# A change to a kernel

A Trainium2 kernel in raw Bass. Each change is traced through the code before it is run; then its result is given, and at the end why.

## The inputs

From the reference program:

~~~python
kernel_name = 'mk_flamingo_gated_d1_seqx_r4_9ecc74'
~~~

The reference program's inputs, by name, type and shape:

~~~text
x: float32 [16, 128, 512]
ctx_2048: float32 [16, 128, 512]
g_xattn: float32 [1]
g_ffn: float32 [1]
L0_xattn_Wq: float32 [128, 128]
L0_xattn_bq: float32 [128]
L0_xattn_Wk: float32 [128, 128]
L0_xattn_bk: float32 [128]
L0_xattn_Wv: float32 [128, 128]
L0_xattn_bv: float32 [128]
L0_xattn_Wo: float32 [128, 128]
L0_xattn_bo: float32 [128]
L0_ffn_gate_up_packed: int32 [2816, 64]
L0_ffn_gate_up_scales: float16 [4, 2816]
L0_ffn_down_packed: int32 [512, 176]
L0_ffn_down_scales: float16 [11, 512]
~~~

## The kernel

This version passes the check below. Parts that the changes do not touch are left out, as marked.

~~~python
from contextlib import ExitStack
import numpy as np
import concourse.bass as bass
from concourse import mybir
ALU = mybir.AluOpType
ACT = mybir.ActivationFunctionType
AXIS_X = mybir.AxisListType.X
F32 = mybir.dt.float32
F32R = mybir.dt.float32r
BF16 = mybir.dt.bfloat16
F16 = mybir.dt.float16
FP8E3 = mybir.dt.float8e3
U32 = mybir.dt.uint32
P = 128
B = 16
T = 512
HEADS = 8
KC = P // HEADS
ROT = KC // 2
KT = T // P
INNER = 1408
IT = INNER // P
GU = 2 * INNER // P
LN_EPS = 1e-5
RMS_EPS = 1e-6
SCORE_SCALE = KC ** -0.5
STACK = 64
PARTS = 3
MAX_ROW = P - 1
OFF = -200.0
QUAD = 4
GROUP = 4
GU_WORDS, DN_WORDS = GU * T // 8, KT * INNER // 8
WORDS = GU_WORDS + DN_WORDS
PIECES = (slice(0, GU_WORDS // 2), slice(GU_WORDS // 2, GU_WORDS), slice(GU_WORDS, WORDS))
UNITS = 4
RING = 3
TILES = HEADS * KT
PER_SLOT = TILES // (UNITS * QUAD)
HALF_LOADS = 10
SPLIT_STORES = 2
def score_tiles(unit, slot):
    ahead, n = (2, 0) if unit == UNITS - 1 else (1, unit + 1)
    first = (n * QUAD + slot) * PER_SLOT
    return ahead, list(range(first, first + PER_SLOT))
def bank_before(at, n):
    return at - (RING if n >= RING else TILES - max(m for m in range(TILES) if m % RING == n) + n)
def turn_of(b, p):
    return b // 2 if isinstance(b, int) else (b - p) // 2
def attend(nc, d, keep):
    with ExitStack() as ctx:
        sb = lambda name, shape, dt: ctx.enter_context(nc.sbuf_tensor(name, shape, dt))
        ps = lambda name, shape, dt: ctx.enter_context(nc.psum_tensor(name, shape, dt))
        sem = lambda name: ctx.enter_context(nc.semaphore(name))
        two = range(2)
# ... lines 56 to 66 left out
        stats = [sb(f"stats{p}", [P, 6], F32) for p in two]
        moments = [sb(f"moments{p}", [P, 2], F32) for p in two]
        rstd = [sb(f"rstd{p}", [P, 2], F32) for p in two]
        proj = [sb(f"proj{p}", [P, 2, T], F32) for p in two]
        swap = [sb(f"swap{p}", [P, T], F32) for p in two]
        split = [sb(f"split{p}", [P, 2, 2, T], F32R) for p in two]
        q_stack = [sb(f"q_stack{p}", [P, HEADS, T], F32R) for p in two]
        k_stack = [sb(f"k_stack{p}", [P, HEADS // 2, T], F32R) for p in two]
        v_ones = [sb(f"v_ones{p}", [P, KT, HEADS, 2 * KC], F32) for p in two]
        x_res = [sb(f"x_res{p}", [P, T], F32) for p in two]
        probs = [sb(f"probs{p}", [P, QUAD, 2, T], F32) for p in two]
        row_max = [sb(f"row_max{p}", [P, HEADS, KT], F32) for p in two]
        neg_max = [sb(f"neg_max{p}", [HEADS * KT, P], F32R) for p in two]
        sums_of = sb("pv_sb", [P, T], F32)
        scale_of = sb("scale_of", [P, T], F32)
        heads_out = sb("heads_out", [P, T], F32)
        quad_out1 = sb("quad_out1", [P, T], F32)
        other_rows = sb("other_rows", [P, 2], F32)
        attn = sb("attn", [P, T], F32)
        wo = sb("wo", [P, P], F32)
        bias_o, gate_bias = sb("bias_o", [P, 1], F32), sb("gate_bias", [P, 1], F32)
        gate_in = sb("gate_in", [P, 2], F32)
# ... lines 89 to 98 left out
        misc_ps = ps("misc_ps", [P, T], F32)
# ... lines 100 to 126 left out
        heads = sem("heads1")
        rests = sem("rests1")
        stored = [sem(f"stored{p}") for p in two]
        v_ready = sem("v_ready")
        half_in = [[sem(f"half_in{p}{h}") for h in two] for p in two]
        x_in = [sem(f"x_in{p}") for p in two]
        scored = sem("scored")
        maxed = sem("maxed")
        max_turned = sem("max_turned")
        max_neg = sem("max_neg")
        max_in = [sem(f"max_in{p}") for p in two]
        st_done = sem("st_done")
        expd = sem("expd")
        pv_done = sem("pv_done")
        pv_out = sem("pv_out")
        passed = sem("passed")
        sums_up = sem("sums_up")
        logs = sem("logs")
        inverses = sem("inverses")
        quad_up = sem("quad_up")
        quad_done = sem("quad_done")
        mixed = sem("mixed")
        attn_ok = sem("attn_ok")
        x_ok = sem("x_ok")
        x_stored = [sem(f"x_stored{p}") for p in two]
        v_cols = [slice(q * KC, (q + 1) * KC) for q in two]
        spread = [[(1 - q) * KC + i % KC for i in range(2 * KC)] for q in two]
        partner = [(i // ROT) * ROT + (i + ROT // 2) % ROT for i in range(32)]
        WEIGHTS, CONSTS, BLANKS = 16 * 3, 16 * 8, 4
        CONSTS_BIAS, CONSTS_ONES, CONSTS_ALL = 5, 7, 8
        half = IT // 2
        parts_of_values = [(vals, rows, part_of, piece, odd) for odd in two for vals, rows, part_of, piece in (
            (keep["gu_vals"], slice(0, half), IT, 0), (keep["gu_vals"], slice(half, IT), IT, 0),
            (keep["gu_vals"], slice(IT, IT + half), IT, 1), (keep["gu_vals"], slice(IT + half, GU), IT, 1),
            (keep["dn_vals"], slice(0, KT // 2), KT, 2), (keep["dn_vals"], slice(KT // 2, KT), KT, 2))]
        starting = lambda b, n: isinstance(b, int) and b < n
        with nc.Block() as block:
            def load_inputs(sp, b, p):
                sp.dma_start(xt[p][:], d["x"][bass.ds(b, 1)].rearrange("a p t -> (a p) t")).then_inc(loaded[p], 16)
                sp.dma_start(ct[p][:], d["ctx"][bass.ds(b, 1)].rearrange("a p t -> (a p) t")).then_inc(loaded[p], 16)
            def load_cv(sp, b):
                sp.dma_start(cv[:], d["ctx"][bass.ds(b, 1)].rearrange("a p t -> (a p) t")).then_inc(cv_in, 16)
            def store_split(sp, b, p):
                sp.wait_ge(rests, 2 * b + 2)
                for w in two:
                    rows = keep["qk_dram"][bass.ds(b, 1), :, :, w * ROT:(w + 1) * ROT].rearrange("a q h c s t -> (a q h) c (s t)")
                    sp.dma_start(rows, split[p][:, w].bitcast(F32).rearrange("p s t -> p (s t)")).then_inc(stored[p], 16)
            def load_half(sp, b, p, h):
                sp.wait_ge(stored[p], turn_of(b, p) * 16 * SPLIT_STORES + 16 * SPLIT_STORES)
                slots = slice(2 * h, 2 * h + 2)
                both = slice(0, 2 * KC)
                for stack, which, parts in ((q_stack, 0, ((0, 1, both), (2 * KC, 1, slice(0, 2 * KC, 2)))),
# ... lines 179 to 181 left out
                    for odd in two:
                        for row, step, take in parts:
                            n = len(range(2 * KC)[take])
                            at = STACK * odd + row
                            rows = stack[p][at:at + (n - 1) * step + 1:step, :, :].bitcast(F32)
                            if which == 0:
                                rows = rows.rearrange("c (j two) t -> c j two t", two=2)[:, :, odd, :]
                            sp.dma_start(rows[:, slots, :], src[odd, take, slots, :]).then_inc(half_in[p][h], 16)
            def load_max(sp, b, p):
                sp.wait_ge(max_neg, b + 1)
                sp.dma_start(q_stack[p][MAX_ROW:MAX_ROW + 1, :, :].bitcast(F32).rearrange("a h t -> a (h t)"),
                             neg_max[p][:].bitcast(F32)).then_inc(max_in[p], 16)
            def load_x(sp, b, p):
                sp.dma_start(x_res[p][:], d["x"][bass.ds(b, 1)].rearrange("a p t -> (a p) t")).then_inc(x_in[p], 16)
            def store_x(sp, b, p):
                sp.wait_ge(x_ok, b + 1)
                sp.dma_start(keep["x_dram"][bass.ds(b, 1)].rearrange("a p t -> (a p) t"), x_res[p][:]).then_inc(x_stored[p], 16)
            def sync_step(sp, b, p, left):
                if left and not starting(b, 1):
                    sp.wait_ge(st_done, b * TILES)
                    load_half(sp, b + 1, 1 - p, 1)
                if left:
                    sp.wait_ge(v_done, b + 1)
                    load_cv(sp, b + 1)
                if left >= 4:
                    sp.wait_ge(pass_done, b + 3)
                    load_inputs(sp, b + 4, p)
                if not starting(b, 2):
                    store_x(sp, b - 2, p)
                if left >= 2:
                    sp.wait_ge(st_done, b * TILES + TILES // 2)
                    load_half(sp, b + 2, p, 0)
                if left >= 3:
                    store_split(sp, b + 3, 1 - p)
                if not starting(b, 2):
                    sp.wait_ge(x_stored[p], turn_of(b, p) * 16)
                    load_x(sp, b, p)
                if left:
                    load_max(sp, b + 1, 1 - p)
            @block.sync
            def _(sp):
# ... lines 223 to 237 left out
                for n in range(2):
                    rows = slice(n * INNER, (n + 1) * INNER)
                    sp.dma_start(packed[:, PIECES[n]].rearrange("p (t w) -> p t w", t=IT),
                                 d["gate_up_packed"][rows, :].rearrange("(t p) w -> p t w", p=P)).then_inc(packed_in[n], 16)
                sp.dma_start(packed[:, PIECES[2]].rearrange("p (t w) -> p t w", t=KT),
                             d["down_packed"].rearrange("(t p) w -> p t w", p=P)).then_inc(packed_in[2], 16)
# ... lines 244 to 256 left out
                for b in two:
                    sync_step(sp, b, b, B - 1 - b)
                with sp.Fori(1, B // 2 - 2) as i:
                    for p in two:
                        sync_step(sp, i * 2 + p, p, 4)
                for b in range(B - 4, B):
                    sync_step(sp, b, b % 2, B - 1 - b)
                for b in (B - 2, B - 1):
                    store_x(sp, b, b % 2)
                for p in two:
                    sp.wait_ge(x_stored[p], 16 * (B // 2))
            def project_rot(pe, n, p, out):
                pe.wait_ge(normed, n + 1)
                pe.wait_ge(loaded[p], turn_of(n, p) * 32 + 32)
                for rows, w, x in ((halves[0], wq, xn), (halves[1], wk, ct)):
                    last = nc.tensor.matmul(out[rows], w[:, halves[0]], x[p][:], start=True, stop=True)
                last.then_inc(rot_done, 1)
            def project_pass(pe, n, p, out):
                for rows, w, x in ((halves[0], wq, xn), (halves[1], wk, ct)):
                    last = nc.tensor.matmul(out[rows], w[:, halves[1]], x[p][:], start=True, stop=True)
                last.then_inc(pass_done, 1)
            def project_v(pe, b):
                pe.wait_ge(cv_in, b * 16 + 16)
                for k in range(KT):
                    last = nc.tensor.matmul(misc_ps[:, k * P:(k + 1) * P], cv[:, k * P:(k + 1) * P], wv[:], start=True, stop=True)
                last.then_inc(v_done, 1)
            def score(pe, b, p, tiles):
                rows = slice(0, MAX_ROW)
                for n in tiles:
                    head, qt = n // KT, n % KT
                    at = b * TILES + n
                    if n % (TILES // 2) == 0:
                        pe.wait_ge(half_in[p][n // (TILES // 2)], turn_of(b, p) * 16 * HALF_LOADS + 16 * HALF_LOADS)
                    if not (starting(b, 1) and n < RING):
                        pe.wait_ge(maxed, bank_before(at, n) + 1)
                    nc.tensor.matmul(s_ps[n % RING][:], q_stack[p][rows, head, qt * P:(qt + 1) * P],
                                     k_stack[p][rows, head // 2, :], start=True, stop=True).then_inc(scored, 1)
            def turn_max(pe, b, p):
                pe.wait_ge(maxed, b * TILES + TILES)
                pe.wait_ge(v_ready, b + 1)
                nc.tensor.transpose(misc_ps[0:HEADS * KT, 0:P], row_max[p][:].rearrange("p h k -> p (h k)"),
                                    keep["ident"][:]).then_inc(max_turned, 1)
# ... lines 299 to 313 left out
            def mix(pe, b):
                pe.wait_ge(quad_done, b * 2 + 2)
                nc.tensor.matmul(misc_ps[:], wo[:], heads_out[:], start=True, stop=True).then_inc(mixed, 1)
            def misc_free(pe, b):
                if starting(b, 2):
                    pe.wait_ge(max_neg, b + 1)
                else:
                    pe.wait_ge(attn_ok, b - 1)
            def tensor_step(pe, b, p, left):
                for unit in range(UNITS):
                    for slot in range(QUAD):
                        ahead, tiles = score_tiles(unit, slot)
                        if ahead > left:
                            tiles = []
                        score(pe, b + ahead, (p + ahead) % 2, tiles[:1])
                        if unit == 0 and slot == 0:
                            pe.wait_ge(max_in[p], turn_of(b, p) * 16 + 16)
                        head = (unit // 2) * QUAD + slot
                        for k in range(2):
                            n = 2 * (unit * QUAD + slot) + k
                            if not (starting(b, 1) and n < RING):
                                pe.wait_ge(expd, bank_before(b * TILES + n, n) + 1)
                            kt = 2 * (unit % 2) + k
                            nc.tensor.matmul(st_ps[n % RING][:], k_stack[p][:, head // 2, kt * P:(kt + 1) * P],
                                             q_stack[p][:, head, :], start=True, stop=True).then_inc(st_done, 1)
                        score(pe, b + ahead, (p + ahead) % 2, tiles[1:])
                        if unit == UNITS - 1 and slot == 0 and left:
# ... lines 341 to 357 left out
                        if unit == 3 and slot == 2 and not starting(b, 1):
                            if left:
                                pe.wait_ge(max_neg, b + 2)
                            else:
                                misc_free(pe, b)
                            mix(pe, b - 1)
            @block.tensor
            def _(pe):
# ... lines 366 to 373 left out
                pe.wait_ge(scales_f32, 2)
                nc.tensor.transpose(pv_ps[:, 0:KT * GU], gu_sc32[:], keep["ident"][0:KT * GU, 0:KT * GU]).then_inc(scales_t, 1)
                nc.tensor.transpose(pv_ps[:, KT * GU:KT * GU + IT * KT], dn_sc32[:],
                                    keep["ident"][0:IT * KT, 0:IT * KT]).then_inc(scales_t, 1)
# ... lines 378 to 393 left out
            def inverse_dev(act, n, p):
                act.wait_ge(stat, n * 2 + 2)
                nc.scalar.activation(rstd[p][:, 0:1], moments[p][:, 1:2], ACT.Ln, bias=eps[:]).then_inc(var_log, 1)
                act.wait_ge(var_log, n + 1)
                nc.scalar.activation(rstd[p][:, 1:2], rstd[p][:, 0:1], ACT.Exp, scale=-0.5).then_inc(dev, 1)
            def bias_rot(act, n, p, rot_ps):
                act.wait_ge(rot_done, n + 1)
                nc.scalar.activation(proj[p][:, 0], rot_ps, ACT.Identity, bias=bias[:, 0:1], scale=scale[:]).then_inc(biased, 1)
            def bias_pass(act, n, p, pass_ps):
                act.wait_ge(pass_done, n + 1)
                if not starting(n, 2):
                    act.wait_ge(rests, n * 2 - 3)
                nc.scalar.activation(proj[p][:, 1], pass_ps, ACT.Identity, bias=bias[:, 1:2], scale=scale[:]).then_inc(biased, 1)
            def head_pass(act, n, p, pass_ps):
                if not starting(n, 2):
                    act.wait_ge(stored[p], turn_of(n, p) * 16 * SPLIT_STORES)
                nc.scalar.activation(split[p][:, 1, 0], pass_ps, ACT.Identity, bias=bias[:, 1:2], scale=scale[:]).then_inc(heads, 1)
            def head_rot(act, n, p):
                act.wait_ge(rotated, n + 1)
                nc.scalar.activation(split[p][:, 0, 0], swap[p][:], ACT.Copy).then_inc(heads, 1)
            def quad_out(act, b, quad):
                act.wait_ge(pv_done, b * UNITS + 2 * quad + 2)
                if not (starting(b, 1) and quad == 0):
                    act.wait_ge(quad_done, b * 2 + quad)
                nc.scalar.activation(sums_of[:], pv_ps[:], ACT.Copy).then_inc(pv_out, 1)
            def quad_inverse(act, b, quad):
                act.wait_ge(sums_up, b * 2 + quad + 1)
                nc.scalar.activation(scale_of[:], scale_of[:], ACT.Ln).then_inc(logs, 1)
                act.wait_ge(logs, b * 2 + quad + 1)
                nc.scalar.activation(scale_of[:], scale_of[:], ACT.Exp, bias=other_rows[:, quad:quad + 1], scale=-1.0).then_inc(inverses, 1)
            def gate(act, b):
                act.wait_ge(mixed, b + 1)
                if not starting(b, 1):
                    act.wait_ge(x_ok, b)
                nc.scalar.activation(attn[:], misc_ps[:], ACT.Identity, bias=gate_bias[:], scale=keep["gates"][:, 0:1]).then_inc(attn_ok, 1)
# ... lines 429 to 486 left out
            def statistics(dve, n, p):
                dve.wait_ge(loaded[p], turn_of(n, p) * 32 + 32)
                nc.vector.bn_stats(stats[p][:], xt[p][:]).then_inc(stat, 1)
                dve.wait_ge(stat, n * 2 + 1)
                dve.sem_inc(passed, 1)
                nc.vector.bn_aggr(moments[p][:], stats[p][:]).then_inc(stat, 1)
            def normalise(dve, n, p):
                dve.wait_ge(dev, n + 1)
                if not starting(n, 2):
                    dve.wait_ge(pass_done, n - 1)
                nc.vector.tensor_scalar(xn[p][:], xt[p][:], moments[p][:, 0:1], rstd[p][:, 1:2], ALU.subtract,
                                        ALU.mult).then_inc(normed, 1)
            def find_partners(dve, n, p):
                dve.wait_ge(biased, n * 2 + 1)
                if not starting(n, 2):
                    dve.wait_ge(rests, n * 2 - 2)
                dve.sem_inc(passed, 1)
                nc.vector.stream_shuffle(swap[p][:], proj[p][:, 0], partner).then_inc(swapped, 1)
            def take_v(dve, b, p):
                dve.wait_ge(v_done, b + 1)
                if not starting(b, 2):
                    dve.wait_ge(pv_done, b * UNITS - UNITS)
                for q in two:
                    quad = slice(q * QUAD, (q + 1) * QUAD)
                    last = nc.vector.tensor_tensor(
                        v_ones[p][:, :, quad, v_cols[q]], misc_ps[:].rearrange("p (k h c) -> p k h c", k=KT, c=KC)[:, :, quad, :],
                        bias_v[:].rearrange("p (h c) -> p h c", c=KC)[:, quad, :].unsqueeze(1).to_broadcast([P, KT, QUAD, KC]),
                        ALU.add)
                last.then_inc(v_ready, 1)
            def maxima(dve, b, p, tiles):
                for n in tiles:
                    head, qt = n // KT, n % KT
                    dve.wait_ge(scored, b * TILES + n + 1)
                    if n == 0 and not starting(b, 2):
                        dve.wait_ge(max_turned, b - 1)
                    nc.vector.tensor_reduce(row_max[p][:, head, qt:qt + 1], s_ps[n % RING][:], AXIS_X,
                                            ALU.max).then_inc(maxed, 1)
            def negate(dve, b, p):
                dve.wait_ge(max_turned, b + 1)
                if not starting(b, 2):
                    dve.wait_ge(max_in[p], turn_of(b, p) * 16)
                nc.vector.tensor_scalar(neg_max[p][:], misc_ps[0:HEADS * KT, 0:P], -1.0, None, ALU.mult).then_inc(max_neg, 1)
            def quad_sums(dve, b, quad):
                dve.wait_ge(pv_out, b * 2 + quad + 1)
                dve.sem_inc(passed, 1)
                nc.vector.stream_shuffle(scale_of[:], sums_of[:], spread[quad]).then_inc(sums_up, 1)
            def nibble_values(dve, n):
                vals, rows, part_of, piece, odd = parts_of_values[n]
                by = (part_a, part_b)[odd][:, PIECES[piece]].bitcast(FP8E3).rearrange("p (t c) -> p t c", t=part_of)
                first = rows.start - (IT if piece == 1 else 0)
                nc.vector.tensor_copy(vals[:, rows, odd, :], by[:, first:first + rows.stop - rows.start, :]).then_inc(vals_ok, 1)
            def vector_step(dve, b, p, left):
                for unit in range(UNITS):
# ... lines 540 to 559 left out
            def _(dve):
# ... lines 561 to 566 left out
                for column in two:
                    nc.vector.tensor_scalar(bias[:, column:column + 1], bias[:, column:column + 1], scale[:], None,
                                            ALU.mult).then_inc(consts, 1)
                for p in two:
                    nc.vector.memset(v_ones[p][:], 1.0).then_inc(consts, 1)
# ... lines 572 to 583 left out
                dve.wait_ge(gated, 1)
                nc.vector.tensor_tensor(gate_bias[:], bias_o[:], keep["gates"][:, 0:1], ALU.mult).then_inc(consts, 1)
                for n, w in enumerate(PIECES):
                    dve.wait_ge(packed_in[n], 16)
# ... lines 588 to 594 left out
                    nc.vector.tensor_tensor(part_a[:, w], part_a[:, w], sign[:, w], ALU.bitwise_or).then_inc(bits, 1)
                    nc.vector.tensor_scalar(packed[:, w], packed[:, w], 0x80808080, None, ALU.bitwise_and).then_inc(bits, 1)
                    dve.wait_ge(bits, 6 * n + 5)
                    nc.vector.tensor_tensor(part_b[:, w], part_b[:, w], packed[:, w], ALU.bitwise_or).then_inc(bits, 1)
                dve.wait_ge(scales_t, 2)
                nc.vector.tensor_copy(keep["gu_sc"][:].rearrange("p g t -> p (g t)"), pv_ps[:, 0:KT * GU]).then_inc(scales_ok, 1)
                nc.vector.tensor_copy(keep["dn_sc"][:].rearrange("p g t -> p (g t)"), pv_ps[:, KT * GU:KT * GU + IT * KT]).then_inc(scales_ok, 1)
                maxima(dve, 0, 0, range(TILES))
                negate(dve, 0, 0)
# ... lines 604 to 612 left out
            def rotate(pool, n, p):
                pool.wait_ge(swapped, n + 1)
                nc.gpsimd.tensor_tensor(proj[p][:, 0], proj[p][:, 0], cos[:], ALU.mult).then_inc(cosine, 1)
                nc.gpsimd.tensor_tensor(swap[p][:], swap[p][:], sin[:], ALU.mult).then_inc(sine, 1)
                pool.wait_ge(cosine, n + 1)
                pool.wait_ge(sine, n + 1)
                nc.gpsimd.tensor_tensor(swap[p][:], swap[p][:], proj[p][:, 0], ALU.add).then_inc(rotated, 1)
            def rest_pass(pool, n, p):
                pool.wait_ge(heads, n * 2 + 1)
                nc.gpsimd.tensor_tensor(split[p][:, 1, 1], proj[p][:, 1], split[p][:, 1, 0].bitcast(F32),
                                        ALU.subtract).then_inc(rests, 1)
            def rest_rot(pool, n, p):
                pool.wait_ge(heads, n * 2 + 2)
                nc.gpsimd.tensor_tensor(split[p][:, 0, 1], swap[p][:], split[p][:, 0, 0].bitcast(F32),
                                        ALU.subtract).then_inc(rests, 1)
            def quad_scale(pool, b, quad):
                pool.wait_ge(inverses, b * 2 + quad + 1)
                if quad == 0:
                    if not starting(b, 1):
                        pool.wait_ge(mixed, b)
                    nc.gpsimd.tensor_tensor(heads_out[:], sums_of[:], scale_of[:], ALU.mult).then_inc(quad_done, 1)
                else:
                    nc.gpsimd.tensor_tensor(quad_out1[:], sums_of[:], scale_of[:], ALU.mult).then_inc(quad_up, 1)
                    pool.wait_ge(quad_up, b + 1)
                    pool.wait_ge(quad_done, b * 2 + 1)
                    nc.gpsimd.tensor_tensor(heads_out[:], heads_out[:], quad_out1[:], ALU.add).then_inc(quad_done, 1)
            def residual(pool, b, p):
                pool.wait_ge(x_in[p], turn_of(b, p) * 16 + 16)
                pool.wait_ge(attn_ok, b + 1)
                nc.gpsimd.tensor_tensor(x_res[p][:], x_res[p][:], attn[:], ALU.add).then_inc(x_ok, 1)
            def pool_step(pool, b, p, left):
                if not starting(b, 2):
                    residual(pool, b - 2, p)
                if left >= 3:
                    rotate(pool, b + 3, 1 - p)
                    rest_pass(pool, b + 3, 1 - p)
                if not starting(b, 1):
                    quad_scale(pool, b - 1, 1)
                if left >= 3:
                    rest_rot(pool, b + 3, 1 - p)
                quad_scale(pool, b, 0)
            @block.gpsimd
            def _(pool):
                for tile in q_stack:
                    nc.gpsimd.memset(tile[:].bitcast(F32), 0.0).then_inc(blank, 1)
                for tile in k_stack:
                    nc.gpsimd.memset(tile[:].bitcast(F32), 1.0).then_inc(blank, 1)
                pool.wait_ge(const_in, CONSTS)
                for n in range(3):
# ... lines 662 to 674 left out
AHEAD = 4
TILES_W = GU + KT * -(-IT // KT)
def feed_forward(nc, d, keep):
    with ExitStack() as ctx:
        sb = lambda name, shape, dt: ctx.enter_context(nc.sbuf_tensor(name, shape, dt))
        ps = lambda name, shape, dt: ctx.enter_context(nc.psum_tensor(name, shape, dt))
        sem = lambda name: ctx.enter_context(nc.semaphore(name))
        two = range(2)
        groups = B // GROUP
        ORDER = [k for bank in ((IT - 2) % 2, (IT - 1) % 2) for k in (2 * bank, 2 * bank + 1)]
        xg = [sb(f"xg{p}", [P, GROUP, T], F32) for p in two]
# ... lines 686 to 693 left out
        silu = [sb(f"silu{p}", [P, T], F32) for p in two]
        hidden = [sb(f"hidden{p}", [P, T], F32) for p in two]
# ... lines 696 to 699 left out
        y_out = sb("y_out", [P, GROUP, T], F32)
# ... lines 701 to 709 left out
        heads = sem("heads3")
        rests = sem("rests3")
        gu_done = sem("gu_done")
        silu_ok = sem("silu_ok")
        hid_ok = sem("hid_ok")
        h_heads = sem("h_heads")
        h_rests = sem("h_rests")
        h_bf16s = sem("h_bf16s")
        down = sem("down")
        squared = sem("squared")
        rooted = sem("rooted")
        scaled = sem("scaled3")
        y_ok = sem("y_ok")
        stored = sem("stored3")
        gu_vals, dn_vals, gu_sc, dn_sc = (keep[n] for n in ("gu_vals", "dn_vals", "gu_sc", "dn_sc"))
        wtile = silu + hidden
        wt_ps = [y_ps[:, p, :].rearrange("p (k o) -> p k o", o=P) for p in range(AHEAD)]
        w_scaled = [sem("w_scaled_dve"), sem("w_scaled_pool")]
        w_turned = sem("w_turned")
        w_heads = sem("w_heads")
        w_rests = sem("w_rests")
        chunks = [(t, g0, min(KT, IT - g0)) for t in range(KT) for g0 in range(0, IT, KT)]
        LOOPED = GU // AHEAD
        STATS, LN, TURN = (LOOPED - 1) * AHEAD, LOOPED * AHEAD, GU + 2
        def source(t):
            if isinstance(t, int) and t >= GU:
                row, g0, n = chunks[t - GU]
                return n, [dn_vals[:, row, o, g0 * 64:(g0 + n) * 64] for o in range(2)], dn_sc[:, g0:g0 + n, row]
            return (KT, [gu_vals[:, bass.ds(t, 1), o, :].rearrange("p a c -> p (a c)") for o in range(2)],
                    gu_sc[:, :, bass.ds(t, 1)].rearrange("p g a -> p (g a)"))
        def place(kind, t):
            if isinstance(t, int) and t >= GU:
                row, g0, n = chunks[t - GU]
                return keep["dn_" + kind][:, g0:g0 + n, row * P:(row + 1) * P]
            return keep["gu_" + kind][:, :, bass.ds(t * P, P)]
        def scale_tile(tensor_tensor, t, p):
            n, vals, scales = source(t)
            for odd in range(2):
                out = wtile[p][:, 0:n * P].rearrange("p (g c two) -> p g c two", g=n, two=2)[:, :, :, odd]
                last = tensor_tensor(out, vals[odd].rearrange("p (g c) -> p g c", g=n),
                                     scales.unsqueeze(2).to_broadcast([P, n, P // 2]), ALU.mult)
            last.then_inc(w_scaled[0 if p == 0 else 1], 1)
        with nc.Block() as block:
            @block.sync
            def _(sp):
                def load(g, p):
                    sp.dma_start(xg[p][:], keep["x_dram"][bass.ds(g * GROUP, GROUP)].rearrange("j p t -> p j t")).then_inc(xg_in[p], 16)
                def store(g):
                    sp.wait_ge(y_ok, g * GROUP + GROUP)
                    sp.dma_start(d["out"][bass.ds(g * GROUP, GROUP)].rearrange("j p t -> p j t"), y_out[:]).then_inc(stored, 16)
                for p in two:
                    load(p, p)
                with sp.Fori(0, groups // 2 - 1) as i:
                    for p in two:
                        g = i * 2 + p
                        store(g)
                        load(g + 2, p)
                for p in two:
                    store(groups - 2 + p)
                sp.wait_ge(stored, 16 * groups)
            def weight_rest(dve, t, p):
                dve.wait_ge(w_heads, t + 1)
                nc.vector.tensor_tensor(place("rest", t), wt_ps[p][:, 0:source(t)[0], :], place("head", t).bitcast(F32),
                                        ALU.subtract).then_inc(w_rests, 1)
                if p == 0 and not (isinstance(t, int) and t + AHEAD >= TILES_W):
                    scale_tile(nc.vector.tensor_tensor, t + AHEAD, p)
            def statistics(dve, g, i, p):
                dve.wait_ge(xg_in[p], i * 16 + 16)
                for j in range(GROUP):
                    nc.vector.bn_stats(stats[:, j, :], xg[p][:, j, :]).then_inc(stat, 1)
                for j in range(GROUP):
                    dve.wait_ge(stat, g * 8 + j + 1)
                    nc.vector.bn_aggr(moments[:, j, :], stats[:, j, :]).then_inc(stat, 1)
            def normalise(dve, g, p):
                dve.wait_ge(dev, g + 1)
                nc.vector.reciprocal(rstd[:, 1, :], rstd[:, 0, :]).then_inc(inv, 1)
                dve.wait_ge(inv, g + 1)
                for j in range(GROUP):
                    nc.vector.tensor_scalar(xn[:, j, :], xg[p][:, j, :], moments[:, j, 0:1], rstd[:, 1, j:j + 1],
                                            ALU.subtract, ALU.mult).then_inc(normed, 1)
            def input_rests(dve, g, part):
                for n in (2 * part, 2 * part + 1):
                    k = ORDER[n]
                    dve.wait_ge(heads, g * 8 + 2 * n + 2)
                    nc.vector.tensor_tensor(x_rest[:, k], gu_ps[k // 2][:, k % 2], x_head[:, k].bitcast(F32),
                                            ALU.subtract).then_inc(rests, 1)
            def vector_group(dve, i, p, last):
                g = i * 2 + p
                for t in range(IT):
                    at = g * IT + t
                    dve.wait_ge(silu_ok, at + 1)
                    if not (isinstance(g, int) and g == 0 and t < 2):
                        dve.wait_ge(h_bf16s, at - 1)
                    nc.vector.tensor_tensor(hidden[t % 2][:], gu_ps[t % 2][:, 1], silu[t % 2][:], ALU.mult).then_inc(hid_ok, 1)
                    dve.wait_ge(h_heads, at + 1)
                    nc.vector.tensor_tensor(h_rest[t % 2][:], hidden[t % 2][:], h_head[t % 2][:].bitcast(F32),
                                            ALU.subtract).then_inc(h_rests, 1)
                    if t == IT // 2 and not last:
                        statistics(dve, g + 1, i + p, 1 - p)
# ... lines 809 to 815 left out
                dve.wait_ge(scaled, g * 2 + 1)
                nc.vector.tensor_scalar(rms[:, 2, :], rms[:, 2, :], keep["gates"][:, 1:2], None, ALU.mult).then_inc(scaled, 1)
                dve.wait_ge(scaled, g * 2 + 2)
                for j in range(GROUP):
                    nc.vector.scalar_tensor_tensor(y_out[:, j, :], y_ps[:, j, :], rms[:, 2, j:j + 1], xg[p][:, j, :],
                                                   ALU.mult, ALU.add).then_inc(y_ok, 1)
            @block.vector
            def _(dve):
# ... lines 824 to 846 left out
            def weight_head(act, t, p):
                act.wait_ge(w_turned, t + 1)
                nc.scalar.activation(place("head", t), wt_ps[p][:, 0:source(t)[0], :], ACT.Copy).then_inc(w_heads, 1)
            @block.gpsimd
            def _(pool):
                def step(t, p):
                    if not (isinstance(t, int) and t < AHEAD):
                        pool.wait_ge(w_turned, t - AHEAD + 1)
                    scale_tile(nc.gpsimd.tensor_tensor, t, p)
                for p in range(1, AHEAD):
# ... lines 857 to 863 left out
            def deviations(act, g):
                act.wait_ge(stat, g * 8 + 8)
                nc.scalar.activation(rstd[:, 0, :], moments[:, :, 1], ACT.Sqrt, bias=eps[:, 0:1]).then_inc(dev, 1)
            def input_heads(act, g, part):
                for n in (2 * part, 2 * part + 1):
                    k = ORDER[n]
                    act.wait_ge(turned, g * KT + n + 1)
                    nc.scalar.activation(x_head[:, k], gu_ps[k // 2][:, k % 2], ACT.Copy).then_inc(heads, 1)
                    nc.scalar.activation(x_bf16[:, k], gu_ps[k // 2][:, k % 2], ACT.Copy).then_inc(heads, 1)
            def scalar_group(act, g, last):
                for t in range(IT):
                    at = g * IT + t
                    act.wait_ge(gu_done, at + 1)
                    nc.scalar.activation(silu[t % 2][:], gu_ps[t % 2][:, 0], ACT.Silu).then_inc(silu_ok, 1)
                    if t == IT - 1 and not last:
                        input_heads(act, g + 1, 0)
                    act.wait_ge(hid_ok, at + 1)
                    if not (isinstance(g, int) and g == 0 and t < 2):
                        act.wait_ge(down, at - 1)
                    nc.scalar.activation(h_head[t % 2][:], hidden[t % 2][:], ACT.Copy).then_inc(h_heads, 1)
                    nc.scalar.activation(h_bf16[t % 2][:], hidden[t % 2][:], ACT.Copy).then_inc(h_bf16s, 1)
                    if t == IT // 2 and not last:
                        deviations(act, g + 1)
                if not last:
                    input_heads(act, g + 1, 1)
                act.wait_ge(down, g * IT + IT)
                if not (isinstance(g, int) and g == 0):
                    act.wait_ge(stored, g * 16)
                for j in range(GROUP):
                    nc.scalar.activation(y_out[:, j], y_ps[:, j, :], ACT.Square, accum_out=rms[:, 0, j:j + 1]).then_inc(squared, 1)
                act.wait_ge(squared, g * GROUP + GROUP)
                nc.scalar.activation(rms[:, 1, :], rms[:, 0, :], ACT.Sqrt, bias=eps[:, 1:2], scale=1.0 / T).then_inc(rooted, 1)
            @block.scalar
            def _(act):
                with act.Fori(0, LOOPED) as i:
                    for p in range(AHEAD):
                        weight_head(act, i * AHEAD + p, p)
                for t in range(LOOPED * AHEAD, TILES_W):
                    if t == LN:
# ... lines 903 to 911 left out
                scalar_group(act, groups - 1, True)
            def turn_weight(pe, t, p):
                rounds = t // AHEAD if isinstance(t, int) else (t - p) // AHEAD
                pe.wait_ge(w_scaled[0 if p == 0 else 1], rounds + 1 if p == 0 else rounds * (AHEAD - 1) + p)
                if not (isinstance(t, int) and t < AHEAD):
                    pe.wait_ge(w_rests, t - AHEAD + 1)
                for k in range(source(t)[0]):
                    last = nc.tensor.transpose(wt_ps[p][:, k, :], wtile[p][:, k * P:(k + 1) * P], keep["ident"][:])
                last.then_inc(w_turned, 1)
            def gate_up(pe, g, t):
                at = g * IT + t
                if t == 0:
                    pe.wait_ge(heads, g * 8 + 8)
                    pe.wait_ge(rests, g * 4 + 4)
                elif t > 1:
                    pe.wait_ge(hid_ok, at - 1)
                for half, col in ((0, t * P), (1, INNER + t * P)):
                    for k in range(KT):
                        head = keep["gu_head"][:, k, col:col + P]
                        nc.tensor.matmul(gu_ps[t % 2][:, half], head, x_head[:, k], start=(k == 0), stop=False)
                        nc.tensor.matmul(gu_ps[t % 2][:, half], head, x_rest[:, k], start=False, stop=False)
                    for k in range(KT):
                        last = nc.tensor.matmul(gu_ps[t % 2][:, half], keep["gu_rest"][:, k, col:col + P], x_bf16[:, k],
                                                start=False, stop=(k == KT - 1))
                last.then_inc(gu_done, 1)
            def project_down(pe, g, t, first):
                at = g * IT + t
                pe.wait_ge(h_heads, at + 1)
                pe.wait_ge(h_rests, at + 1)
                pe.wait_ge(h_bf16s, at + 1)
                if t == 0 and not first:
                    pe.wait_ge(y_ok, g * GROUP)
                for j in range(GROUP):
                    cols = slice(j * P, (j + 1) * P)
                    for n, (h, w) in enumerate(((h_head, "dn_head"), (h_rest, "dn_head"), (h_bf16, "dn_rest"))):
                        last = nc.tensor.matmul(y_ps[:, j, :], h[t % 2][:, cols], keep[w][:, t, :],
                                                start=(t == 0 and n == 0), stop=(t == IT - 1 and n == 2))
                last.then_inc(down, 1)
            def turn_inputs(pe, g, part):
                if part == 0:
                    pe.wait_ge(normed, g * GROUP + GROUP)
                for k in ORDER[2 * part:2 * part + 2]:
                    for j in range(GROUP):
                        last = nc.tensor.transpose(gu_ps[k // 2][:, k % 2, j * P:(j + 1) * P], xn[:, j, k * P:(k + 1) * P],
                                                   keep["ident"][:])
                    last.then_inc(turned, 1)
            def tensor_group(pe, g, first, last):
                for t in range(IT):
                    gate_up(pe, g, t)
                    if t == IT - 1 and not last:
                        pe.wait_ge(hid_ok, g * IT + IT - 1)
                        turn_inputs(pe, g + 1, 0)
                    if t:
                        project_down(pe, g, t - 1, first)
                if not last:
                    pe.wait_ge(hid_ok, g * IT + IT)
                    turn_inputs(pe, g + 1, 1)
                project_down(pe, g, IT - 1, first)
            @block.tensor
            def _(pe):
                for p in range(AHEAD):
                    turn_weight(pe, p, p)
                with pe.Fori(1, LOOPED) as i:
                    for p in range(AHEAD):
                        turn_weight(pe, i * AHEAD + p, p)
                for t in range(LOOPED * AHEAD, TILES_W):
                    if t == TURN:
                        for part in two:
                            turn_inputs(pe, 0, part)
                    turn_weight(pe, t, t % AHEAD)
                pe.wait_ge(w_rests, TILES_W)
                tensor_group(pe, 0, True, False)
                with pe.Fori(1, groups - 1) as g:
                    tensor_group(pe, g, False, False)
                tensor_group(pe, groups - 1, False, True)
def build(nc, d):
    with ExitStack() as ctx:
        sb = lambda name, shape, dt: ctx.enter_context(nc.sbuf_tensor(name, shape, dt))
        keep = {
            "ident": sb("ident", [P, P], F32),
            "gu_vals": sb("gu_vals", [P, GU, 2, T // 2], BF16),
            "dn_vals": sb("dn_vals", [P, KT, 2, INNER // 2], BF16),
            "gu_sc": sb("gu_sc", [P, KT, GU], F32),
            "dn_sc": sb("dn_sc", [P, IT, KT], F32),
            "gates": sb("gates", [P, 2], F32),
            "qk_dram": nc.dram_tensor("qk_scratch", [B, 2, HEADS, KC, 2, T], F32).ap(),
            "x_dram": nc.dram_tensor("x_scratch", [B, P, T], F32).ap(),
        }
        attend(nc, d, keep)
        keep.update({
            "gu_head": sb("gu_head", [P, KT, 2 * INNER], F32R),
            "gu_rest": sb("gu_rest", [P, KT, 2 * INNER], BF16),
            "dn_head": sb("dn_head", [P, IT, T], F32R),
            "dn_rest": sb("dn_rest", [P, IT, T], BF16),
        })
        feed_forward(nc, d, keep)
def kernel(**inputs):
# ... lines 1009 to 1019 left out
    arrays = {
# ... lines 1021 to 1026 left out
        "cos": np.tile(cos, (2 * HEADS, 1)).astype(np.float32), "sin": np.tile(sin, (2 * HEADS, 1)).astype(np.float32),
# ... lines 1028 to 1030 left out
    d = {name: nc.dram_tensor(name + "_dram", v.shape, mybir.dt.from_np(v.dtype), kind="ExternalInput").ap()
         for name, v in arrays.items()}
    d["out"] = nc.dram_tensor("out_dram", (B, P, T), F32, kind="ExternalOutput").ap()
# ... lines 1034 to 1037 left out
~~~

## The check

Each version is built for the chip and then run in the instruction-level simulator with its race detector on. The run must end, and the outputs must be finite and agree with the reference within bounds. A version can fail by a data race, a semaphore race, a deadlock, NaN or inf, wrong values, a read of memory that it has not written, or a refusal by the build. The simulator fills memory that was never written with NaN and refuses most reads of bytes that still belong to an earlier tile.

## Change 1, to the kernel above

~~~diff
--- before.py
+++ after.py
@@ -26,7 +26,7 @@
 SCORE_SCALE = KC ** -0.5
 STACK = 64
 PARTS = 3
-MAX_ROW = P - 1
+MAX_ROWS = 2
 OFF = -200.0
 QUAD = 4
 GROUP = 4
@@ -73,10 +73,10 @@
         q_stack = [sb(f"q_stack{p}", [P, HEADS, T], F32R) for p in two]
         k_stack = [sb(f"k_stack{p}", [P, HEADS // 2, T], F32R) for p in two]
         v_ones = [sb(f"v_ones{p}", [P, KT, HEADS, 2 * KC], F32) for p in two]
-        x_res = [sb(f"x_res{p}", [P, T], F32) for p in two]
+        x_res = keep["x_res"]
         probs = [sb(f"probs{p}", [P, QUAD, 2, T], F32) for p in two]
         row_max = [sb(f"row_max{p}", [P, HEADS, KT], F32) for p in two]
-        neg_max = [sb(f"neg_max{p}", [HEADS * KT, P], F32R) for p in two]
+        neg_max = [sb(f"neg_max{p}", [HEADS * KT, MAX_ROWS, P], F32R) for p in two]
         sums_of = sb("pv_sb", [P, T], F32)
         scale_of = sb("scale_of", [P, T], F32)
         heads_out = sb("heads_out", [P, T], F32)
@@ -133,6 +133,7 @@
         scored = sem("scored")
         maxed = sem("maxed")
         max_turned = sem("max_turned")
+        max_head = sem("max_head")
         max_neg = sem("max_neg")
         max_in = [sem(f"max_in{p}") for p in two]
         st_done = sem("st_done")
@@ -148,7 +149,7 @@
         mixed = sem("mixed")
         attn_ok = sem("attn_ok")
         x_ok = sem("x_ok")
-        x_stored = [sem(f"x_stored{p}") for p in two]
+        x_stored = keep["x_stored"]
         v_cols = [slice(q * KC, (q + 1) * KC) for q in two]
         spread = [[(1 - q) * KC + i % KC for i in range(2 * KC)] for q in two]
         partner = [(i // ROT) * ROT + (i + ROT // 2) % ROT for i in range(32)]
@@ -189,8 +190,10 @@
                             sp.dma_start(rows[:, slots, :], src[odd, take, slots, :]).then_inc(half_in[p][h], 16)
             def load_max(sp, b, p):
                 sp.wait_ge(max_neg, b + 1)
-                sp.dma_start(q_stack[p][MAX_ROW:MAX_ROW + 1, :, :].bitcast(F32).rearrange("a h t -> a (h t)"),
-                             neg_max[p][:].bitcast(F32)).then_inc(max_in[p], 16)
+                for r in range(MAX_ROWS):
+                    row = P - MAX_ROWS + r
+                    sp.dma_start(q_stack[p][row:row + 1, :, :].bitcast(F32).rearrange("a h t -> a (h t)"),
+                                 neg_max[p][:, r, :].bitcast(F32)).then_inc(max_in[p], 16)
             def load_x(sp, b, p):
                 sp.dma_start(x_res[p][:], d["x"][bass.ds(b, 1)].rearrange("a p t -> (a p) t")).then_inc(x_in[p], 16)
             def store_x(sp, b, p):
@@ -263,8 +266,6 @@
                     sync_step(sp, b, b % 2, B - 1 - b)
                 for b in (B - 2, B - 1):
                     store_x(sp, b, b % 2)
-                for p in two:
-                    sp.wait_ge(x_stored[p], 16 * (B // 2))
             def project_rot(pe, n, p, out):
                 pe.wait_ge(normed, n + 1)
                 pe.wait_ge(loaded[p], turn_of(n, p) * 32 + 32)
@@ -281,7 +282,7 @@
                     last = nc.tensor.matmul(misc_ps[:, k * P:(k + 1) * P], cv[:, k * P:(k + 1) * P], wv[:], start=True, stop=True)
                 last.then_inc(v_done, 1)
             def score(pe, b, p, tiles):
-                rows = slice(0, MAX_ROW)
+                rows = slice(0, P - MAX_ROWS)
                 for n in tiles:
                     head, qt = n // KT, n % KT
                     at = b * TILES + n
@@ -327,7 +328,7 @@
                             tiles = []
                         score(pe, b + ahead, (p + ahead) % 2, tiles[:1])
                         if unit == 0 and slot == 0:
-                            pe.wait_ge(max_in[p], turn_of(b, p) * 16 + 16)
+                            pe.wait_ge(max_in[p], (turn_of(b, p) + 1) * 16 * MAX_ROWS)
                         head = (unit // 2) * QUAD + slot
                         for k in range(2):
                             n = 2 * (unit * QUAD + slot) + k
@@ -524,8 +525,12 @@
             def negate(dve, b, p):
                 dve.wait_ge(max_turned, b + 1)
                 if not starting(b, 2):
-                    dve.wait_ge(max_in[p], turn_of(b, p) * 16)
-                nc.vector.tensor_scalar(neg_max[p][:], misc_ps[0:HEADS * KT, 0:P], -1.0, None, ALU.mult).then_inc(max_neg, 1)
+                    dve.wait_ge(max_in[p], turn_of(b, p) * 16 * MAX_ROWS)
+                head, rest = neg_max[p][:, 0, :], neg_max[p][:, 1, :]
+                nc.vector.tensor_scalar(head, misc_ps[0:HEADS * KT, 0:P], -1.0, None, ALU.mult).then_inc(max_head, 1)
+                dve.wait_ge(max_head, b + 1)
+                nc.vector.scalar_tensor_tensor(rest, misc_ps[0:HEADS * KT, 0:P], -1.0, head.bitcast(F32), ALU.mult,
+                                               ALU.subtract).then_inc(max_neg, 1)
             def quad_sums(dve, b, quad):
                 dve.wait_ge(pv_out, b * 2 + quad + 1)
                 dve.sem_inc(passed, 1)
@@ -716,13 +721,14 @@
         h_rests = sem("h_rests")
         h_bf16s = sem("h_bf16s")
         down = sem("down")
+        y_done = sem("y_done")
         squared = sem("squared")
         rooted = sem("rooted")
         scaled = sem("scaled3")
         y_ok = sem("y_ok")
         stored = sem("stored3")
         gu_vals, dn_vals, gu_sc, dn_sc = (keep[n] for n in ("gu_vals", "dn_vals", "gu_sc", "dn_sc"))
-        wtile = silu + hidden
+        wtile = [xg[1][:, j, :] for j in range(AHEAD)]
         wt_ps = [y_ps[:, p, :].rearrange("p (k o) -> p k o", o=P) for p in range(AHEAD)]
         w_scaled = [sem("w_scaled_dve"), sem("w_scaled_pool")]
         w_turned = sem("w_turned")
@@ -730,7 +736,7 @@
         w_rests = sem("w_rests")
         chunks = [(t, g0, min(KT, IT - g0)) for t in range(KT) for g0 in range(0, IT, KT)]
         LOOPED = GU // AHEAD
-        STATS, LN, TURN = (LOOPED - 1) * AHEAD, LOOPED * AHEAD, GU + 2
+        STATS, LN, TURN, BEHIND = (LOOPED - 1) * AHEAD, LOOPED * AHEAD, GU, GU + 6
         def source(t):
             if isinstance(t, int) and t >= GU:
                 row, g0, n = chunks[t - GU]
@@ -755,10 +761,14 @@
                 def load(g, p):
                     sp.dma_start(xg[p][:], keep["x_dram"][bass.ds(g * GROUP, GROUP)].rearrange("j p t -> p j t")).then_inc(xg_in[p], 16)
                 def store(g):
-                    sp.wait_ge(y_ok, g * GROUP + GROUP)
-                    sp.dma_start(d["out"][bass.ds(g * GROUP, GROUP)].rearrange("j p t -> p j t"), y_out[:]).then_inc(stored, 16)
-                for p in two:
-                    load(p, p)
+                    for j in range(GROUP):
+                        sp.wait_ge(y_ok, g * GROUP + j + 1)
+                        sp.dma_start(d["out"][bass.ds(g * GROUP + j, 1)].rearrange("a p t -> (a p) t"), y_out[:, j]).then_inc(stored, 16)
+                load(0, 0)
+                for stored_p in keep["x_stored"]:
+                    sp.wait_ge(stored_p, 16 * (B // 2))
+                sp.wait_ge(w_turned, TILES_W)
+                load(1, 1)
                 with sp.Fori(0, groups // 2 - 1) as i:
                     for p in two:
                         g = i * 2 + p
@@ -766,7 +776,7 @@
                         load(g + 2, p)
                 for p in two:
                     store(groups - 2 + p)
-                sp.wait_ge(stored, 16 * groups)
+                sp.wait_ge(stored, 16 * B)
             def weight_rest(dve, t, p):
                 dve.wait_ge(w_heads, t + 1)
                 nc.vector.tensor_tensor(place("rest", t), wt_ps[p][:, 0:source(t)[0], :], place("head", t).bitcast(F32),
@@ -886,10 +896,13 @@
                         deviations(act, g + 1)
                 if not last:
                     input_heads(act, g + 1, 1)
-                act.wait_ge(down, g * IT + IT)
                 if not (isinstance(g, int) and g == 0):
-                    act.wait_ge(stored, g * 16)
+                    act.wait_ge(stored, g * 16 * GROUP)
                 for j in range(GROUP):
+                    if j < GROUP - 1:
+                        act.wait_ge(y_done, g * (GROUP - 1) + j + 1)
+                    else:
+                        act.wait_ge(down, g * IT + IT)
                     nc.scalar.activation(y_out[:, j], y_ps[:, j, :], ACT.Square, accum_out=rms[:, 0, j:j + 1]).then_inc(squared, 1)
                 act.wait_ge(squared, g * GROUP + GROUP)
                 nc.scalar.activation(rms[:, 1, :], rms[:, 0, :], ACT.Sqrt, bias=eps[:, 1:2], scale=1.0 / T).then_inc(rooted, 1)
@@ -946,6 +959,8 @@
                     for n, (h, w) in enumerate(((h_head, "dn_head"), (h_rest, "dn_head"), (h_bf16, "dn_rest"))):
                         last = nc.tensor.matmul(y_ps[:, j, :], h[t % 2][:, cols], keep[w][:, t, :],
                                                 start=(t == 0 and n == 0), stop=(t == IT - 1 and n == 2))
+                    if t == IT - 1 and j < GROUP - 1:
+                        last.then_inc(y_done, 1)
                 last.then_inc(down, 1)
             def turn_inputs(pe, g, part):
                 if part == 0:
@@ -958,6 +973,11 @@
             def tensor_group(pe, g, first, last):
                 for t in range(IT):
                     gate_up(pe, g, t)
+                    if first and t == 0:
+                        for tile in range(BEHIND, TILES_W):
+                            turn_weight(pe, tile, tile % AHEAD)
+                    if first and t == 1:
+                        pe.wait_ge(w_rests, TILES_W)
                     if t == IT - 1 and not last:
                         pe.wait_ge(hid_ok, g * IT + IT - 1)
                         turn_inputs(pe, g + 1, 0)
@@ -974,12 +994,12 @@
                 with pe.Fori(1, LOOPED) as i:
                     for p in range(AHEAD):
                         turn_weight(pe, i * AHEAD + p, p)
-                for t in range(LOOPED * AHEAD, TILES_W):
+                for t in range(LOOPED * AHEAD, BEHIND):
                     if t == TURN:
                         for part in two:
                             turn_inputs(pe, 0, part)
                     turn_weight(pe, t, t % AHEAD)
-                pe.wait_ge(w_rests, TILES_W)
+                pe.wait_ge(w_rests, GU)
                 tensor_group(pe, 0, True, False)
                 with pe.Fori(1, groups - 1) as g:
                     tensor_group(pe, g, False, False)
@@ -993,6 +1013,8 @@
             "dn_vals": sb("dn_vals", [P, KT, 2, INNER // 2], BF16),
             "gu_sc": sb("gu_sc", [P, KT, GU], F32),
             "dn_sc": sb("dn_sc", [P, IT, KT], F32),
+            "x_res": [sb(f"x_res{p}", [P, T], F32) for p in range(2)],
+            "x_stored": [ctx.enter_context(nc.semaphore(f"x_stored{p}")) for p in range(2)],
             "gates": sb("gates", [P, 2], F32),
             "qk_dram": nc.dram_tensor("qk_scratch", [B, 2, HEADS, KC, 2, T], F32).ap(),
             "x_dram": nc.dram_tensor("x_scratch", [B, P, T], F32).ap(),
~~~

### Trace

**Step 1. Hunks in order.**
- `MAX_ROW` becomes `MAX_ROWS = 2`.
- `x_res` and `x_stored` move to `keep`. `neg_max` becomes [32, 2, 128]. `max_head` is new.
- `load_max` issues two DMAs, to q_stack rows 126 and 127.
- The closing `x_stored` waits leave `attend`.
- `score` contracts rows 0..125. The `max_in` thresholds double.
- `negate` writes a head and a rest.
- `y_done` is new. `wtile` is four slices of `xg[1]`. `TURN` goes 24 to 22, and `BEHIND` = 28.
- sync: stores are per sample, `load(1, 1)` comes later, and the final `stored` is 256.
- scalar: Square waits on `y_done` per bank. `project_down` increments it.
- tensor: tiles 28..33 are turned after `gate_up(0, 0)`, and the `w_rests` wait is split into 22 and 34.

**Step 2. Is row 126 free?** The printed q parts begin at 0 (32 rows) and at 32 (16 rows) within a stack of 64, so the odd stack ends at 64 + 47 = 111. The k parts are partly left out; `PARTS` * KC = 48 gives the same end. q_stack is preset to 0.0 and k_stack to 1.0, so row 126 acts as a second bias row. Dropping it from `score` drops a product 0 * 1. Consistent.

**Step 3. Arithmetic and legality of `negate`.** Head is -max rounded to F32R. Rest is (misc * -1) - head, so head + rest is -max. The second instruction has one PSUM tensor and one SBUF tensor, and the Trainium skill's PSUM page forbids only two PSUM inputs. Could head be read stale? The Vector page says the DRAIN does not protect a same-engine read; `dve.wait_ge(max_head, b + 1)` closes it. For b = 0 that is 1, for b = 15 it is 16, with one increment per b. `max_neg` then covers both halves, since the second operation started after the first completed.

**Step 4. `max_in` counts.** Each b adds 32. At b = 0 tensor waits for 32; at b = 14, turn 7, for 256. `negate` at b = 2 waits for 32, at b = 14 for 224. The next pair on that parity needs a later `max_neg`, so only this pair can meet the count, and it is met in full. Each source is [32, 128] with a pitch of 256 elements; partitions still come from dim 0. Each destination is 4096 elements.

**Step 5. Removing the waits on `x_stored`.** What did they protect? The x_dram contents and the x_res bytes. x_res now lives in `keep`, so no later tile takes its bytes. `load(0, 0)` reads samples 0..3 with no new wait. `sync_step` at b = 14 waits `x_stored[0]` >= 112, stores 0, 2, ..., 12; b = 15 does likewise for 1, ..., 13. The same sync queue saw both, so samples 0..3 have landed. Samples 4..15 are loaded only after `sp.wait_ge(stored_p, 16 * (B // 2))`, which is 128 per parity, exactly eight stores. The semaphores outlive `attend`.

**Step 6. Space in `feed_forward`.** keep: 512 + 22528 + 11264 + 352 + 176 + 8 + 4096 = 38936. Weights: 45056 + 22528 + 22528 + 11264 = 101376. Printed buffers: xg 16384, silu 4096, hidden 4096, y_out 8192 = 32768. Left-out ones, with sizes inferred from use: xn 8192, x_head 8192, x_rest 8192 (taken as F32R beside an F32R head), x_bf16 4096, h_head 4096, h_rest 4096, h_bf16 2048 = 38912. Small statistics take about 216. The sum is 212208 against about 208 KiB (about 212,800), leaving about 600 bytes. It fits narrowly, and the inferred dtypes and exact limit are not printed. In `attend`, `neg_max` adds 1024 bytes; that total cannot be formed.

**Step 7. `wtile` on `xg[1]`.** Who else touches it early? TILES_W = 22 + 4 * 3 = 34. `load(1, 1)` follows `sp.wait_ge(w_turned, TILES_W)`, and each transpose waited for its `w_scaled`, so tiles 30..33, the last users of the four slices, are written and read by then. Group 1 statistics wait on `xg_in[1]`. Vector rewrites slice 0 after `w_heads` t + 1, which implies `w_turned`; Pool waits `w_turned` t - 3. silu and hidden no longer alias weight tiles, so early silu writes are harmless.

**Step 8. Late weight tiles.** Tensor turns 20, 21, then the inputs, then 22..27; tile 27 already needs `w_rests` >= 24. The wait for 22 proves gu_head and gu_rest complete, since each rest waited for its head. `gate_up(0, 0)` waits `heads` 8 and `rests` 4, then 28..33 are turned; 28 needs `w_rests` 25. At t = 1 the wait for 34 precedes `project_down(0, 0)`, so y_ps banks and dn weights are free and ready. `gate_up(0, 1)` uses gu_ps[1], drained by `rests` 4.

**Step 9. Can `gate_up(0, 0)` deadlock?** Yes, if scalar or vector does the group 0 input heads or rests after weight tile 33, because 28..33 now follow `gate_up`. Those calls are in left-out lines. The printed `if t == LN:` inside the scalar tail loop and the shared `TURN` constant point to calls at t == TURN. With 22, scalar waits `turned`, tensor turns after tile 21, needing `w_rests` 18, and `normed` 4 comes from work at 20. No cycle then. The printed lines establish no fault, but this remains unproved.

**Step 10. `y_done` and Square.** Banks j = 0..2 add 3 per group: group 0 waits 1, 2, 3, group 3 waits 10, 11, 12. j = 3 uses `down` g * 11 + 11. Each y_ps[:, j] is one 2 KiB bank, so Square reads bank j while tensor writes j + 1. Matmuls complete in order, and the increment sits on the final matmul of its bank. The next group's y_ps write still waits `y_ok`.

**Step 11. Stores.** A store of sample j waits `y_ok` g * 4 + j + 1. Scalar waits `stored` g * 64: 64 for group 1, 192 for group 3. Group g stores need group g's `y_ok`, which follows this wait, so no later store can fill the count. `load(g + 2, p)` follows the j = 3 wait, after the last read of xg[p]. The end is 16 * 16 = 256.

**Step 12. Weighing.** No printed line gives a race, wrong value or stale read. The riskiest new access is `load(1, 1)` over the weight tiles, closed by `sp.wait_ge(w_turned, TILES_W)`. The residual risks are the unprinted input-head placement (deadlock) and the narrow SBUF total (build refusal). The forecast is a pass.

Verdict before the run: it passes the check (chance of passing: 81 in 100).

### Result

The version passed the check.

## Why change 1 passed

A near version read memory that it had not written, or went out of bounds:

~~~text
RuntimeError: Attempt to read data for sbuf tensor x_res1 (id: 47) accessed memory that's potentially conflicting with
  - xg1 (line 684, 
~~~

From that version to this one:

~~~diff
--- before.py
+++ after.py
@@ -74,5 +74,5 @@
         k_stack = [sb(f"k_stack{p}", [P, HEADS // 2, T], F32R) for p in two]
         v_ones = [sb(f"v_ones{p}", [P, KT, HEADS, 2 * KC], F32) for p in two]
-        x_res = [sb(f"x_res{p}", [P, T], F32) for p in two]
+        x_res = keep["x_res"]
         probs = [sb(f"probs{p}", [P, QUAD, 2, T], F32) for p in two]
         row_max = [sb(f"row_max{p}", [P, HEADS, KT], F32) for p in two]
@@ -1014,4 +1014,5 @@
             "gu_sc": sb("gu_sc", [P, KT, GU], F32),
             "dn_sc": sb("dn_sc", [P, IT, KT], F32),
+            "x_res": [sb(f"x_res{p}", [P, T], F32) for p in range(2)],
             "x_stored": [ctx.enter_context(nc.semaphore(f"x_stored{p}")) for p in range(2)],
             "gates": sb("gates", [P, 2], F32),
~~~

The removed tail of `attend` held `sp.wait_ge(x_stored[p], 16 * (B // 2))`. It kept the last `store_x` DMAs, which read `x_res`, from running past the end of `attend`, where its tensors are freed. In the changed version a store can still be in flight when `feed_forward` allocates `xg`.

In the near version `x_res` was allocated inside `attend`. Its message says a read of `x_res1` touched memory potentially conflicting with `xg1`. The likely reader is the last odd store. The message names no writer; `xg1` now holds the early weight tiles through `wtile`, written by Vector and Pool with no wait on `x_stored`, so they are the likely one.

The line that keeps it right is `"x_res": [sb(f"x_res{p}", ...)]` in `keep`: those bytes outlive both functions and no later tensor gets them. The DRAM side is kept by `sp.wait_ge(stored_p, 16 * (B // 2))`, 128 per parity, before `load(1, 1)`. `load(0, 0)` needs only samples 0..3, landed since the `x_stored` waits at b = 14 and 15.

The rule, that an asynchronous reader must finish or its tensor outlive it, comes from the code's scoping and the message. The earlier kernel was protected by the removed waits.

On a chip. No chip run of this version is shown, and a pass in the simulator leaves that open.

The trace in hindsight. The forecast was right. Step 5 decided it: it asked what the removed waits protected and closed the SBUF half with `x_res` in `keep` and the DRAM half with 112 and 128. Step 12 named `load(1, 1)` over the weight tiles as riskiest, while the near version failed on the `x_res` bytes of step 5. Step 9 rested on a guess about left-out calls, step 6 on inferred shapes and dtypes (212208 bytes, about 600 to spare), step 2 partly on left-out k parts. The pass settles that the group 0 input heads do not deadlock in the simulator and that the build finds space; it does not confirm the margin of about 600.

To carry over. When a closing wait on DMA stores is dropped from a scope whose tensors are freed, check both sides of each store: the store must finish before its SBUF source's bytes are written again, or the source must outlive the scope, and the DRAM destination needs a wait before its later reader.
